# Rebalancing the layer-norm statistics between the Vector engine and GpSimd, a new start-up order, and smaller final routing groups

A Trainium2 kernel in raw Bass, reviewed for correctness before it was run.

## The reference

~~~python
import numpy as np
import jax
import jax.numpy as jnp
def _softmax(x, axis=-1):
    return jax.nn.softmax(x, axis=axis)
def _gelu(x):
    return jax.nn.gelu(x, approximate=True)
def _silu(x):
    return jax.nn.silu(x)
def _sigmoid(x):
    return jax.nn.sigmoid(x)
def _layernorm(x, axis=-1, eps=1e-05):
    m = jnp.mean(x, axis=axis, keepdims=True)
    v = jnp.var(x, axis=axis, keepdims=True)
    return (x - m) / jnp.sqrt(v + eps)
def _scatter_add(tgt, idx, src, axis=0):
    return tgt.at[idx].add(src)
def _segment_sum(src, seg, n):
    return jax.ops.segment_sum(src, seg, n)
kernel_name = 'mk_seq_preln_d1_jaxref_r8_c82277'
def setup_inputs(seed: int=0):
    np.random.seed(seed)
    _w = jnp.asarray
    def _L0_attn_setup():
        import jax, jax.numpy as jnp
        import numpy as np
        D_ATT_IN = 128
        NUM_HEADS = 16
        D_Q = 64
        D_V = 64
        D_MODEL = 128
        def _trunc_normal(key, shape, std):
            return jax.random.truncated_normal(key, -3.0, 3.0, shape, dtype=jnp.float32) * std
        key = jax.random.key(seed)
        k_x, k_q, k_k, k_v, k_o = jax.random.split(key, 5)
        def init_w(k, out_f, in_f):
            s = np.sqrt(2.0 / (in_f + out_f))
            return _trunc_normal(k, (out_f, in_f), s)
        return {'in_features': jax.random.normal(k_x, (4, 256, D_ATT_IN), dtype=jnp.float32), 'w_q': init_w(k_q, NUM_HEADS * D_Q, D_ATT_IN), 'w_k': init_w(k_k, NUM_HEADS * D_Q, D_ATT_IN), 'w_v': init_w(k_v, NUM_HEADS * D_V, D_ATT_IN), 'w_o': init_w(k_o, D_MODEL, NUM_HEADS * D_V)}
    _L0_attn_in = _L0_attn_setup()
    def _L0_ffn_setup():
        import jax, jax.numpy as jnp
        import numpy as np
        E, K, D, H = (8, 2, 128, 256)
        B, S = (1, 128)
        def _grouped_swiglu(x_sorted, counts, w1, w2, w3):
            if hasattr(jax.lax, 'ragged_dot'):
                gs = counts.astype(jnp.int32)
                h = jax.nn.silu(jax.lax.ragged_dot(x_sorted, w1, gs)) * jax.lax.ragged_dot(x_sorted, w3, gs)
                return jax.lax.ragged_dot(h, w2, gs)
            pos = jnp.arange(x_sorted.shape[0])
            eid = jnp.searchsorted(jnp.cumsum(counts), pos, side='right')
            out = jnp.zeros((x_sorted.shape[0], w2.shape[-1]), x_sorted.dtype)
            for e in range(w1.shape[0]):
                xm = jnp.where((eid == e)[:, None], x_sorted, 0.0)
                he = jax.nn.silu(xm @ w1[e]) * (xm @ w3[e])
                out = out + he @ w2[e]
            return out
        key = jax.random.key(seed)
        k0, k1, k2, k3, k4 = jax.random.split(key, 5)
        sD = 1.0 / np.sqrt(D)
        sH = 1.0 / np.sqrt(H)
        return {'hidden_states': jax.random.normal(k0, (B, S, D), jnp.float32), 'gate_w': jax.random.normal(k1, (E, D), jnp.float32) * sD, 'w1': jax.random.normal(k2, (E, D, H), jnp.float32) * sD, 'w2': jax.random.normal(k3, (E, H, D), jnp.float32) * sH, 'w3': jax.random.normal(k4, (E, D, H), jnp.float32) * sD}
    _L0_ffn_in = _L0_ffn_setup()
    _d = {'L0_attn_in_features': _L0_attn_in['in_features'], 'L0_attn_w_q': _L0_attn_in['w_q'], 'L0_attn_w_k': _L0_attn_in['w_k'], 'L0_attn_w_v': _L0_attn_in['w_v'], 'L0_attn_w_o': _L0_attn_in['w_o'], 'L0_ffn_gate_w': _L0_ffn_in['gate_w'], 'L0_ffn_w1': _L0_ffn_in['w1'], 'L0_ffn_w2': _L0_ffn_in['w2'], 'L0_ffn_w3': _L0_ffn_in['w3']}
    _x0 = _d['L0_attn_in_features']
    _d['L0_attn_in_features'] = jax.random.normal(jax.random.fold_in(jax.random.key(seed), 1), (4, 1024, 128), dtype=_x0.dtype)
    del _x0
    return _d
def reference(L0_attn_in_features, L0_attn_w_q, L0_attn_w_k, L0_attn_w_v, L0_attn_w_o, L0_ffn_gate_w, L0_ffn_w1, L0_ffn_w2, L0_ffn_w3):
    def _L0_attn_ref(in_features, w_q, w_k, w_v, w_o):
        import jax, jax.numpy as jnp
        import numpy as np
        D_ATT_IN = 128
        NUM_HEADS = 16
        D_Q = 64
        D_V = 64
        D_MODEL = 128
        def _trunc_normal(key, shape, std):
            return jax.random.truncated_normal(key, -3.0, 3.0, shape, dtype=jnp.float32) * std
        q = jnp.einsum('oi,bsi->bso', w_q, in_features)
        k = jnp.einsum('oi,bsi->bso', w_k, in_features)
        v = jnp.einsum('oi,bsi->bso', w_v, in_features)
        s = in_features.shape[-2]
        scores = jnp.einsum('bqd,bkd->bqk', q, k) / jnp.sqrt(jnp.asarray(k.shape[-1], q.dtype))
        causal = jnp.tril(jnp.ones((s, s), dtype=bool))
        scores = jnp.where(causal[None, :, :], scores, -jnp.inf)
        att = jax.nn.softmax(scores, axis=-1)
        ctx = jnp.einsum('bqk,bkd->bqd', att, v)
        return jnp.einsum('oi,bsi->bso', w_o, ctx)
    def _L0_ffn_ref(hidden_states, gate_w, w1, w2, w3):
        import jax, jax.numpy as jnp
        import numpy as np
        E, K, D, H = (8, 2, 128, 256)
        B, S = (1, 128)
        def _grouped_swiglu(x_sorted, counts, w1, w2, w3):
            if hasattr(jax.lax, 'ragged_dot'):
                gs = counts.astype(jnp.int32)
                h = jax.nn.silu(jax.lax.ragged_dot(x_sorted, w1, gs)) * jax.lax.ragged_dot(x_sorted, w3, gs)
                return jax.lax.ragged_dot(h, w2, gs)
            pos = jnp.arange(x_sorted.shape[0])
            eid = jnp.searchsorted(jnp.cumsum(counts), pos, side='right')
            out = jnp.zeros((x_sorted.shape[0], w2.shape[-1]), x_sorted.dtype)
            for e in range(w1.shape[0]):
                xm = jnp.where((eid == e)[:, None], x_sorted, 0.0)
                he = jax.nn.silu(xm @ w1[e]) * (xm @ w3[e])
                out = out + he @ w2[e]
            return out
        x = hidden_states.reshape(-1, D)
        N = x.shape[0]
        scores = jax.nn.softmax(x @ gate_w.T, axis=-1)
        top_scores, sel = jax.lax.top_k(scores, K)
        sel_flat = sel.T.reshape(-1)
        scores_flat = top_scores.T.reshape(-1)
        order = jnp.argsort(sel_flat, stable=True)
        tok_sorted = order % N
        scores_sorted = scores_flat[order]
        counts = jnp.bincount(sel_flat, length=E)
        x_sorted = x[tok_sorted]
        y = _grouped_swiglu(x_sorted, counts, w1, w2, w3)
        weighted = y * scores_sorted[:, None]
        out = jnp.zeros((N, D), x.dtype).at[tok_sorted].add(weighted)
        return out.reshape(hidden_states.shape)
    x = L0_attn_in_features
    x = x + _L0_attn_ref(_layernorm(x, axis=-1), L0_attn_w_q, L0_attn_w_k, L0_attn_w_v, L0_attn_w_o)
    x = x + _L0_ffn_ref(_layernorm(x, axis=-1), L0_ffn_gate_w, L0_ffn_w1, L0_ffn_w2, L0_ffn_w3)
    return x
_drawn_inputs = setup_inputs
def setup_inputs(seed=0):
    import zlib
    import numpy as np
    out = dict(_drawn_inputs(seed))
    spreads = {}
    factors = {}
    for name, (base, spread) in spreads.items():
        noise = np.random.default_rng([zlib.crc32(name.encode()), seed]).standard_normal(out[name].shape)
        drawn = base * np.exp(spread * noise) if base else spread * noise
        out[name] = jnp.asarray(drawn.astype(out[name].dtype))
    for name, factor in factors.items():
        out[name] = (out[name] * factor).astype(out[name].dtype)
    return out
~~~

## The kernel before

This version passed the check below.

Parts that the change does not touch are left out, as marked.

~~~python
from contextlib import ExitStack
import numpy as np
import concourse.bass as bass
from concourse import mybir
P = 128
B, S, D = 4, 1024, 128
E, H, K = 8, 256, 2
F_ATT = 1024
EPS = 1e-5
N_TOK = B * S
QT = S // P
PAIR = 2
NU = PAIR * QT
N_TILES = B * QT
FC = F_ATT // P
GROUPS = [(a, 4) for a in range(0, N_TILES - 8, 4)] + [(N_TILES - 8, 8)]
MOST = max(n for _, n in GROUPS)
NG = len(GROUPS)
HEAD, NEXT = 2, 4
ROWS_RING = 16
GROUPS_OF = {a + n: gr for gr, (a, n) in enumerate(GROUPS) for n in range(GROUPS[gr][1])}
ROW = D + 4
COL_DEST, COL_W = D, D + 1
STRETCH = N_TOK + P
LANES = 8
OUT_LANES = 2 * LANES
MOST_TILES = (K * N_TOK + E * (P - 1)) // P
NT = -(-MOST_TILES // LANES) * LANES
SPARE = NT - K * N_TOK // P
HALF = 4
ROWS_HALF = K * P * sum(n for _, n in GROUPS[:HALF + 1])
NT0 = (ROWS_HALF - E * (P - 1)) // P // LANES * LANES
LISTS = [(0, NT0), (NT0, NT)]
N_PARTS = 5
M0 = NT0 // LANES
XS_ROWS = E * STRETCH + SPARE * P
YB_ROWS = K * N_TOK + (E + SPARE) * P
MASK = -3.0e38
IN_RANGE = "counts add up to K * N_TOK, and the expert number of a list entry is clamped to E - 1"
PARTS = 2
WIDE = H // P * D
UP = PARTS * 2 * H // WIDE
LIST0 = 4
XT_LEAD, TV_LEAD, S_LEAD = 3, 2, 1
STAT1_LEAD, NORM1_LEAD, STAT1_GROUP = 9, 4, 4
PV_LAG, X1_LAG, NORM2_LAG, X2T_LAG, L_LAG, TOP_LAG = 1, 2, 3, 4, 5, 6
ROUTE_LAG, RANK_LAG, PLACE_LAG = 6, 7, 8
def build(nc, x, w_q, w_k, w_v, w_o, gate_w, w1, w2, w3, out):
    f32, bf16 = mybir.dt.float32, mybir.dt.bfloat16
    f32r = mybir.dt.float32r
    i32, u32 = mybir.dt.int32, mybir.dt.uint32
    ALU, ACT, AX = mybir.AluOpType, mybir.ActivationFunctionType, mybir.AxisListType
    ds = bass.ds
    xs = nc.dram_tensor("expert_rows", (XS_ROWS, ROW), f32, kind="Internal").ap()
    yb = nc.dram_tensor("choice_rows", (YB_ROWS, D), f32, kind="Internal").ap()
    ctx = ExitStack()
    with ctx:
        def sb(name, shape, dt=f32):
            return ctx.enter_context(nc.sbuf_tensor(name, shape, dt))
        def pb(name):
            return ctx.enter_context(nc.psum_tensor(name, [P, 512], f32))
        def sem(name):
            return ctx.enter_context(nc.semaphore(name))
        X = sb("X", [P, N_TILES, D])
        W13 = sb("W13", [P, E * PARTS * 2 * H], f32r)
        W13e = W13[:, :].rearrange("p (e s h) -> p e s h", e=E, s=PARTS)
        w2_sb = sb("w2_sb", [P, E * H // P * D])
        A_sb, M_sb = sb("A_sb", [P, P]), sb("M_sb", [P, P])
        gw_sb, gwT = sb("gw_sb", [E, D]), sb("gwT", [P, E])
        identf, identb = sb("identf", [P, P]), sb("identb", [P, P], bf16)
        maskb = sb("maskb", [P, P], bf16)
        before = sb("before", [P, P], bf16)
        onesb = sb("onesb", [P, P], bf16)
        halves = sb("halves", [P, STAT1_GROUP])
        iota8 = sb("iota8", [P, E])
        stretch0 = sb("stretch0", [P, E])
        dests = sb("dests", [P, B // PAIR, PAIR, QT, K])
        xn = sb("xn", [P, 4, D])
        XX = sb("XX", [P, N_TILES + 4, P])
        TL = sb("TL", [P, N_TILES + L_LAG + TV_LEAD, 2 * P + E])
        first = (NU + L_LAG + TV_LEAD) * (2 * P + E)
        TLf = TL[:, :, :].rearrange("p t c -> p (t c)")
        wq_sb, wk_sb, wo_sb, wv_sb = (TLf[:, first + n * F_ATT:first + (n + 1) * F_ATT] for n in range(4))
        wq_sb, wk_sb, wv_sb = (w.rearrange("p (c d) -> p c d", c=FC) for w in (wq_sb, wk_sb, wv_sb))
        Pr = sb("Pr", [P, 2, S])
        PT = sb("PT", [P, 2, S])
        woT = PT[:, 0, 0:FC * P].rearrange("p (c q) -> p c q", c=FC)
        negmax, rowsum, rinv = (sb(n, [P, N_TILES]) for n in ("negmax", "rowsum", "rinv"))
        bn1, bn2 = sb("bn1", [P, N_TILES, 6]), sb("bn2", [P, N_TILES, 6])
        mv1, mv2 = sb("mv1", [P, N_TILES, 2]), sb("mv2", [P, N_TILES, 2])
        ve1, ve2 = sb("ve1", [P, N_TILES]), sb("ve2", [P, N_TILES])
        rstd1, rstd2 = sb("rstd1", [P, N_TILES]), sb("rstd2", [P, N_TILES])
        rows = sb("rows", [P, ROWS_RING, K, ROW])
# ... lines 94 to 119 left out
        FIN = 4
        NF = N_TILES // FIN
        ZF = 4
        yf = XX[:, 0:ZF * K * FIN, :].rearrange("p (z k i) d -> p z k i d", z=ZF, k=K)
        pS = [ctx.enter_context(nc.psum_tensor(f"scores{i}", [P, 1024], f32)) for i in range(2)]
# ... lines 125 to 151 left out
        N_CONST, N_PADS, M_TILES = 6 + K, 10, NT // LANES
        def is_tile(u):
            return 0 <= u < N_TILES
        def blocks(u):
            return u % NU // PAIR + 1
        def keys_of(u):
# ... lines 158 to 179 left out
        LAST_SLOT = N_TILES - 1 + PLACE_LAG
        assert LAST_SLOT + 1 - N_TILES == LANES
        FIRST_STORE = N_TILES + 3
# ... lines 183 to 186 left out
        def _(sp):
            xv = x.rearrange("b (i p) d -> p b i d", p=P)
            Xv = X[:, :, :].rearrange("p (b i) d -> p b i d", b=B)
            for b in range(PAIR):
                sp.dma_start(Xv[:, b, 0:HEAD, :], xv[:, b, 0:HEAD, :]).then_inc(x_head, 16)
            sp.dma_start(wq_sb, w_q.rearrange("(p c) i -> p c i", p=P)).then_inc(wqk_in, 16)
            sp.dma_start(wk_sb, w_k.rearrange("(p c) i -> p c i", p=P)).then_inc(wqk_in, 16)
            for b in range(PAIR):
                sp.dma_start(Xv[:, b, HEAD:NEXT, :], xv[:, b, HEAD:NEXT, :]).then_inc(x_next, 16)
            sp.dma_start(wo_sb, w_o).then_inc(wo_in, 16)
            sp.dma_start(wv_sb, w_v.rearrange("(p c) i -> p c i", p=P)).then_inc(wv_in, 16)
            sp.dma_start(gw_sb[:, :], gate_w).then_inc(gw_in, 16)
            for b in range(PAIR):
                sp.dma_start(Xv[:, b, NEXT:QT, :], xv[:, b, NEXT:QT, :]).then_inc(x_mid, 16)
            for b in range(PAIR, B):
                sp.dma_start(Xv[:, b, :, :], xv[:, b, :, :]).then_inc(x_tail, 16)
            sp.dma_start(w2_sb[:, :].rearrange("p (e d) -> p e d", d=D),
                         w2.rearrange("e (t p) d -> p (e t) d", p=P)).then_inc(w_in, 16)
            for e in range(E):
# ... lines 206 to 208 left out
                sp.dma_start(w13_raw[:, e % 2, H:2 * H], w3[e]).then_inc(raw_in[e % 2], 16)
            sp.wait_ge(pads_rdy, N_PADS)
            sp.dma_start(xs[E * STRETCH:XS_ROWS, :].rearrange("(j p) c -> p j c", p=P),
                         padrows[:, E:, :]).then_inc(padded, 16)
# ... lines 213 to 222 left out
            def rows_of(groups):
                for gr in groups:
                    sp.wait_ge(scattered[gr], 16 * K * GROUPS[gr][1])
            rows_of(range(HALF + 1))
            sp.wait_ge(list_rdy, 1)
# ... lines 228 to 243 left out
            def fetch(c):
                for k in range(K):
                    sp.dma_start(yf[:, c % ZF, k, :, :], yv[:, k, c, :, :]).then_inc(yf_in[c % ZF], 16)
            for c in range(ZF):
                fetch(c)
            for c in range(ZF, NF):
                sp.wait_ge(sum1, c - ZF + 1)
                fetch(c)
            sp.wait_ge(out_done, 16 * NF)
        @block.gpsimd
        def _(pool):
            nc.gpsimd.memset(identf[:, :], 0.0).then_inc(const0, 1)
            pool.wait_ge(const0, 1)
            nc.gpsimd.affine_select(out=identf[:, :], in_=identf[:, :], compare_op=ALU.not_equal, fill=1.0,
                                    base=0, pattern=[[-1, P]], channel_multiplier=1).then_inc(ident_rdy, 1)
            nc.gpsimd.memset(halves[:, :], -0.5).then_inc(consts, 1)
            def rstd_1(u0):
                t = slice(u0, u0 + STAT1_GROUP)
                pool.wait_ge(mv1_rdy, u0 + STAT1_GROUP)
                nc.gpsimd.tensor_scalar_add(ve1[:, t], mv1[:, t, 1], EPS).then_inc(ve1_rdy, 1)
                pool.wait_ge(ve1_rdy, u0 // STAT1_GROUP + 1)
                nc.gpsimd.tensor_tensor(rstd1[:, t], ve1[:, t], halves[:, :], ALU.pow).then_inc(rstd1_rdy, 1)
            def rstd_2(u):
                pool.wait_ge(mv2_rdy, u + 1)
                nc.gpsimd.tensor_scalar_add(ve2[:, u:u + 1], mv2[:, u, 1:2], EPS).then_inc(ve2_rdy, 1)
                pool.wait_ge(ve2_rdy, u + 1)
                nc.gpsimd.tensor_tensor(rstd2[:, u:u + 1], ve2[:, u:u + 1], halves[:, 0:1],
                                        ALU.pow).then_inc(rstd2_rdy, 1)
            def more_constants():
                nc.gpsimd.memset(maskb[:, :], 0.0).then_inc(const0, 1)
                nc.gpsimd.memset(onesb[:, :], 1.0).then_inc(consts, 1)
                pool.wait_ge(const0, 2)
                pool.wait_ge(consts, 2)
                nc.gpsimd.affine_select(out=maskb[:, :], in_=maskb[:, :], compare_op=ALU.is_ge, fill=MASK,
                                        base=0, pattern=[[-1, P]], channel_multiplier=1).then_inc(consts, 1)
                nc.gpsimd.tensor_copy(identb[:, :], identf[:, :]).then_inc(consts, 1)
                nc.gpsimd.affine_select(out=before[:, :], in_=onesb[:, :], compare_op=ALU.is_gt, fill=0.0,
                                        base=0, pattern=[[1, P]], channel_multiplier=-1).then_inc(consts, 1)
                nc.gpsimd.memset(seen[:, 0, :], 0.0).then_inc(consts, 1)
                for k in range(K):
                    nc.gpsimd.iota(dests[:, :, :, :, k].rearrange("p a h (c i) -> p (a h c) i", i=FIN).bitcast(u32),
                                   [[FIN * P, NF], [1, FIN]],
                                   base=k * N_TOK, channel_multiplier=FIN).then_inc(consts, 1)
                nc.gpsimd.iota(iota8[:, :], [[1, E]], base=0, channel_multiplier=0,
                               allow_small_or_imprecise_dtypes=True).then_inc(pads_rdy, 1)
                nc.gpsimd.iota(stretch0[:, :], [[STRETCH, E]], base=0, channel_multiplier=0,
                               allow_small_or_imprecise_dtypes=True).then_inc(pads_rdy, 1)
                nc.gpsimd.iota(iotat[:, :], [[1, NT]], base=0, channel_multiplier=0,
                               allow_small_or_imprecise_dtypes=True).then_inc(pads_rdy, 1)
                nc.gpsimd.memset(zero8[:, :], 0.0).then_inc(pads_rdy, 1)
                nc.gpsimd.memset(cum[:, :, :], 0.0).then_inc(pads_rdy, 1)
                nc.gpsimd.memset(taken[:, :, :], 0.0).then_inc(pads_rdy, 1)
                nc.gpsimd.memset(wcol[:, 0:LIST0].bitcast(f32), 0.0).then_inc(pads_rdy, 1)
                nc.gpsimd.memset(rows[:, :, :, D:ROW], 0.0).then_inc(pads_rdy, 1)
                nc.gpsimd.memset(padrows[:, :, :], 0.0).then_inc(pads_rdy, 1)
                pool.wait_ge(pads_rdy, N_PADS - 1)
                nc.gpsimd.iota(padrows[:, :, COL_DEST].bitcast(u32), [[P, E + SPARE]], base=K * N_TOK,
                               channel_multiplier=1).then_inc(pads_rdy, 1)
            def scatter(gr, u, k):
                if (u, k) == (GROUPS[gr][0], 0):
                    pool.wait_ge(row_rdy, gr + 1)
                nc.gpsimd.indirect_dma_start(
                    xs, bass.IndirectOffsetOnAxis(ap=slots[:, u, k:k + 1], axis=0),
                    rows[:, u % ROWS_RING, k, :], None).then_inc(scattered[gr], 16)
            def store(r, q):
                pool.wait_ge(y_rdy, r * OUT_LANES + q + 1)
                if not isinstance(r, int):
                    pool.sem_inc(held, 1)
                nc.gpsimd.indirect_dma_start(
                    yb, bass.IndirectOffsetOnAxis(ap=ydest[:, q:q + 1], axis=0),
                    ysb[:, q, :], None).then_inc(y_out[q], 16)
            def split(e):
                pool.wait_ge(raw_in[e % 2], 32 * (e // 2 + 1))
                nc.gpsimd.tensor_copy(W13e[:, e, 0, :], w13_raw[:, e % 2, :]).then_inc(split_hi, 1)
                pool.wait_ge(split_hi, e + 1)
                nc.gpsimd.tensor_tensor(W13e[:, e, 1, :], w13_raw[:, e % 2, :], W13e[:, e, 0, :].bitcast(f32),
                                        ALU.subtract).then_inc(split_lo, 1)
            waiting, room = [], 0.0
            for s in range(-STAT1_LEAD, LAST_SLOT + 1):
                u = s + STAT1_LEAD
                if is_tile(u) and u % STAT1_GROUP == STAT1_GROUP - 1:
                    rstd_1(u - STAT1_GROUP + 1)
                if u == STAT1_GROUP - 1:
                    more_constants()
                if is_tile(s - X1_LAG):
                    rstd_2(s - X1_LAG)
                if s % 2 == 0 and 0 <= s < 2 * E:
                    split(s // 2)
                gr = group_at(s, PLACE_LAG)
                if gr is not None:
                    a, n = GROUPS[gr]
                    waiting += [(gr, v, k) for v in range(a, a + n) for k in range(K)]
                room = min(room + (0.55 * blocks(s) + 0.3 if is_tile(s) else 1.0 if s > 0 else 0.0), 3.0)
                while waiting and room >= 1:
                    scatter(*waiting.pop(0))
                    room -= 1
                if s >= FIRST_STORE:
                    store(0, s - FIRST_STORE)
            for t in range(LAST_SLOT + 1 - FIRST_STORE, NT0):
                store(t // OUT_LANES, t % OUT_LANES)
                for _ in range(min(2, len(waiting))):
                    scatter(*waiting.pop(0))
            with pool.Fori(NT0 // OUT_LANES, NT // OUT_LANES) as r:
                for q in range(OUT_LANES):
                    store(r, q)
            for q in range(NT % OUT_LANES):
                store(NT // OUT_LANES, q)
        @block.tensor
        def _(pe):
            mm = nc.tensor.matmul
            def mixed_read(s):
                if has_tl(s - 1):
                    pe.wait_ge(tl_ev, n_tl(s - 1))
                else:
                    wait(pe, xx_ev, n_xx(s - 1))
                gr = group_at(s - 1, RANK_LAG)
                if gr is not None:
                    pe.wait_ge(place_rdy, gr + 1)
            def transposes(s):
                if xx_apart(s):
                    wait(pe, xx_ev, n_xx(s - 2))
                else:
                    mixed_read(s)
                to = xx_bank(s)
                u, v = s + XT_LEAD, s - X2T_LAG
                if is_tile(u):
                    pe.wait_ge(xn_rdy, u + 1)
                    i = nc.tensor.transpose(to[:, 0:P], xn[:, u % 4, :], identf[:, :])
                if is_tile(v):
                    pe.wait_ge(x2_rdy, v + 1)
                    i = nc.tensor.transpose(to[:, P:2 * P], rows[:, v % ROWS_RING, 0, 0:D], identf[:, :])
                i.then_inc(xx_mm, 1)
            def scores(u):
                pe.wait_ge(tl_ev, n_tl(u - TV_LEAD))
                k0, w = keys_of(u)[0], blocks(u) * P
                for c in range(0, w, 512):
                    n = min(512, w - c) // P
                    first = k0 + PAIR * (c // P)
                    keys = XX[:, first:first + PAIR * (n - 1) + 1:PAIR, :]
                    mm(pS[u % 2][:, c:c + n * P], TL[:, u, 0:P], keys, start=True, stop=c + 512 < w)
                mm(pS[u % 2][:, w - P:w], identb[:, :], maskb[:, :], start=False, stop=True).then_inc(s_mm, 1)
            def projections(s):
                if xx_apart(s):
                    pe.wait_ge(xx_ev, n_xx(s - 1))
                    mixed_read(s)
                else:
                    pe.wait_ge(xx_ev, n_xx(s))
                    if not has_xx(s):
                        mixed_read(s)
                u, v = s + TV_LEAD, s - L_LAG
                if is_tile(u):
                    mm(pM[:, 0:P], A_sb[:, :], XX[:, u, :], start=True, stop=True)
                    i = mm(pM[:, P:2 * P], XX[:, u, :], M_sb[:, :], start=True, stop=True)
                if is_tile(v):
                    i = mm(pM[:, 2 * P:2 * P + E], XX[:, N_TILES + v % 4, :], gwT[:, :], start=True, stop=True)
# ... lines 399 to 408 left out
            def ranks(gr):
# ... lines 410 to 413 left out
                R_ = pM[:, 0:n * E].rearrange("p (a e) -> p a e", a=n)
# ... lines 415 to 437 left out
            for c in range(FC):
                nc.tensor.transpose(pT[c // 4][:, c % 4 * P:(c % 4 + 1) * P], wo_c[:, c, :],
                                    identf[:, :]).then_inc(woT_mm, 1)
            pe.wait_ge(gw_in, 16)
            nc.tensor.transpose(pO[:, 0:E], gw_sb[:, :], identf[0:E, 0:E]).then_inc(gwT_mm, 1)
            pe.wait_ge(wv_in, 16)
            pe.wait_ge(woT_rdy, 2)
            for c in range(FC):
                i = mm(pS[1][:, 0:P], wv_sb[:, c, :], woT[:, c, :], start=c == 0, stop=c == FC - 1)
            i.then_inc(M_mm, 1)
            transposes(1 - XT_LEAD)
            pe.wait_ge(A_rdy, 1)
            pe.wait_ge(M_rdy, 1)
            pe.wait_ge(gwT_rdy, 1)
            pe.wait_ge(consts, N_CONST)
            def turn_x(m, j):
                pe.wait_ge(xt_in[j], 16 * (m + 1))
# ... lines 455 to 545 left out
        def _(act):
# ... lines 547 to 558 left out
            def out_pt(u):
                for c in range(chunks(u + 1) - chunks(u)):
                    n = chunks(u) + c
                    w = (min(4 * c + 4, blocks(u)) - 4 * c) * P
                    act.wait_ge(pt_mm, n + 1)
                    copy(PT[:, u % 2, 4 * c * P:4 * c * P + w], pT[n % 2][:, 0:w], ACT.Copy).then_inc(pt_ev, 1)
            def exps(u):
                w = blocks(u) * P
                act.wait_ge(max_rdy, u + 1)
                copy(Pr[:, u % 2, 0:w], pS[u % 2][:, 0:w], ACT.Exp, bias=negmax[:, u:u + 1], scale=1.0,
                     accum_out=rowsum[:, u:u + 1]).then_inc(p_rdy, 1)
            def silu(m, j):
# ... lines 571 to 575 left out
            def exp_logits(gr):
                a, n = GROUPS[gr]
                act.wait_ge(dlog_rdy, gr + 1)
                copy(elog[:, a:a + n, :], dlog[:, a:a + n, :], ACT.Exp).then_inc(elog_rdy, 1)
            for s in range(-XT_LEAD, LAST_SLOT + 1):
                if s >= N_TILES:
                    silu(0, s - N_TILES)
# ... lines 583 to 586 left out
                if s == -XT_LEAD:
                    act.wait_ge(A_mm, 1)
                    copy(A_sb[:, :], pS[0][:, 0:P], ACT.Copy, scale=float(F_ATT) ** -0.5).then_inc(A_rdy, 1)
                    act.wait_ge(woT_mm, FC)
                    copy(woT[:, FC // 2:, :].rearrange("p c q -> p (c q)"), pT[1][:, :], ACT.Copy).then_inc(woT_rdy, 1)
                if has_tl(s):
                    out_tl(s)
                if is_tile(s):
                    out_pt(s)
                if is_tile(s + S_LEAD):
                    exps(s + S_LEAD)
                if group_at(s, ROUTE_LAG) is not None:
                    exp_logits(group_at(s, ROUTE_LAG))
            with act.Fori(1, M_TILES) as m:
                for j in range(LANES):
                    silu(m, j)
                    out_g(m + (j - 1) // LANES, (j - 1) % LANES)
            out_g(M_TILES - 1, LANES - 1)
            ov = out.rearrange("b (c i p) d -> (b c) p i d", c=NF // B, i=FIN)
            for c in range(NF):
                act.wait_ge(sum1, c + 1)
                act.dma_start(ov[c], X[:, c * FIN:(c + 1) * FIN, :]).then_inc(out_done, 16)
        @block.vector
        def _(dve):
            v = nc.vector
            def stats1(u):
                v.bn_stats(bn1[:, u, :], X[:, token_tile(u), :]).then_inc(bn1_rdy, 1)
            def aggregate1(u):
                dve.wait_ge(bn1_rdy, u + 1)
                v.bn_aggr(mv1[:, u, :], bn1[:, u, :]).then_inc(mv1_rdy, 1)
            def norm1(u):
                dve.wait_ge(rstd1_rdy, u // STAT1_GROUP + 1)
                wait(dve, xx_mm, n_xx(u - 4 - XT_LEAD) if u >= 4 else 0)
                v.tensor_scalar(xn[:, u % 4, :], X[:, token_tile(u), :], mv1[:, u, 0:1], rstd1[:, u:u + 1],
                                ALU.subtract, ALU.mult).then_inc(xn_rdy, 1)
            def maximum(u):
                dve.wait_ge(s_mm, u + 1)
                v.tensor_reduce(negmax[:, u:u + 1], pS[u % 2][:, 0:blocks(u) * P], AX.X, ALU.max,
                                negate=True).then_inc(max_rdy, 1)
            def inverse(u):
                dve.wait_ge(p_rdy, u + 1)
                v.reciprocal(rinv[:, u:u + 1], rowsum[:, u:u + 1]).then_inc(rinv_rdy, 1)
            def attend(u):
                dve.wait_ge(rinv_rdy, u + 1)
                dve.wait_ge(pv_mm, u + 1)
                v.scalar_tensor_tensor(out=X[:, token_tile(u), :], in0=pO[:, 0:D], scalar=rinv[:, u:u + 1],
                                       in1=X[:, token_tile(u), :], op0=ALU.mult, op1=ALU.add).then_inc(x1_rdy, 1)
            def stats2(u):
                dve.wait_ge(x1_rdy, u + 1)
                v.bn_stats(bn2[:, u, :], X[:, token_tile(u), :]).then_inc(bn2_rdy, 1)
            def aggregate2(u):
                dve.wait_ge(bn2_rdy, u + 1)
                v.bn_aggr(mv2[:, u, :], bn2[:, u, :]).then_inc(mv2_rdy, 1)
            def norm2(u):
                dve.wait_ge(rstd2_rdy, u + 1)
                gr = GROUPS_OF.get(u - ROWS_RING)
                if gr is not None and u - ROWS_RING == GROUPS[gr][0]:
                    dve.wait_ge(scattered[gr], 16 * K * GROUPS[gr][1])
                v.tensor_scalar(rows[:, u % ROWS_RING, :, 0:D],
                                X[:, token_tile(u):token_tile(u) + 1, :].to_broadcast([P, K, D]),
                                mv2[:, u, 0:1], rstd2[:, u:u + 1], ALU.subtract, ALU.mult).then_inc(x2_rdy, 1)
            def top_values(u):
                dve.wait_ge(tl_ev, n_tl(u + L_LAG))
                v.max(top[:, u, :], TL[:, u + L_LAG + TV_LEAD, 2 * P:]).then_inc(top_rdy, 1)
            def top_experts(u):
                dve.wait_ge(top_rdy, u + 1)
                v.max_index(topi[:, u, :], top[:, u, :], TL[:, u + L_LAG + TV_LEAD, 2 * P:]).then_inc(topi_rdy, 1)
            def route(gr):
                a, n = GROUPS[gr]
                t = slice(a, a + n)
                dve.wait_ge(topi_rdy, a + n)
                v.tensor_tensor(hot[:, t, :, :], topi[:, t, 0:K].unsqueeze(3).to_broadcast([P, n, K, E]),
# ... lines 659 to 662 left out
                dve.wait_ge(hot_rdy, gr + 1)
                v.tensor_tensor(chosen[:, t, :], hot[:, t, 0, :], hot[:, t, 1, :], ALU.add).then_inc(chosen_rdy, 1)
                dve.wait_ge(chosen_rdy, gr + 1)
                with nc.allow_low_precision("counts of at most 4"):
                    v.tensor_reduce(newc[:, gr, :], chosen[:, t, :].rearrange("p a e -> p e a"), AX.X,
                                    ALU.add).then_inc(newc_rdy, 1)
                dve.wait_ge(newc_rdy, gr + 1)
                v.tensor_tensor(seen[:, gr + 1, :], seen[:, gr, :], newc[:, gr, :], ALU.add).then_inc(seen_rdy, 1)
            def places(gr):
                a, n = GROUPS[gr]
                dve.wait_ge(rank_mm, gr + 1)
                if gr in (HALF, NG - 1):
                    link(v.tensor_copy(cnt[:, gr // (NG - 1), :], pM[0:1, n * E:(n + 1) * E]))
                v.tensor_tensor(place[:, a:a + n, :], pM[:, 0:n * E].rearrange("p (a e) -> p a e", a=n),
                                stretch0[:, :].unsqueeze(1).to_broadcast([P, n, E]), ALU.add).then_inc(place_rdy, 1)
            def place_rows(gr):
                a, n = GROUPS[gr]
                t = slice(a, a + n)
                r = slice(a % ROWS_RING, a % ROWS_RING + n)
                dve.wait_ge(place_rdy, gr + 1)
                v.tensor_tensor(picked[:, gr % 2, 0:n, :, :], hot[:, t, :, :],
                                place[:, t, :].unsqueeze(2).to_broadcast([P, n, K, E]),
                                ALU.mult).then_inc(picked_rdy, 1)
                dve.wait_ge(elog_rdy, gr + 1)
                v.tensor_reduce(esum[:, t], elog[:, t, :], AX.X, ALU.add).then_inc(esum_rdy, 1)
                for h in range(PAIR):
                    i0 = a % NU // PAIR
                    v.tensor_copy(rows[:, r.start + h:r.stop:PAIR, :, COL_DEST].bitcast(u32),
                                  dests[:, a // NU, h, i0:i0 + n // PAIR, :].bitcast(u32))
                dve.wait_ge(esum_rdy, gr + 1)
                v.reciprocal(einv[:, t], esum[:, t]).then_inc(einv_rdy, 1)
                dve.wait_ge(picked_rdy, gr + 1)
                with nc.allow_low_precision("row numbers, exact in float32"):
                    v.tensor_reduce(slots[:, t, :], picked[:, gr % 2, 0:n, :, :], AX.X, ALU.add)
                dve.wait_ge(einv_rdy, gr + 1)
                v.tensor_tensor(rows[:, r, :, COL_W], elog[:, t, 0:K], einv[:, t].unsqueeze(2).to_broadcast([P, n, K]),
# ... lines 699 to 704 left out
            def list_tiles(l, part):
                t0, t1 = LISTS[l]
                n, t = t1 - t0, slice(t0, t1)
                if part == 0:
                    if l == 1:
                        v.tensor_tensor(pad0[:, :], cnt[:, l, :], stretch0[0:1, :], ALU.add).then_inc(pad0_rdy, 1)
                    link(v.tensor_scalar(cnti[:, l, :], cnt[:, l, :], float(l * (P - 1)), None, ALU.add))
                    link(v.tensor_scalar(ntiles[:, l, :], cnti[:, l, :], P.bit_length() - 1, None, ALU.logical_shift_right))
                    link(v.tensor_copy(ntf[:, l, :], ntiles[:, l, :]))
                elif part == 1:
                    link(v.tensor_tensor(new[:, l, :], ntf[:, l, :], taken[:, l, 0:E], ALU.subtract))
                    link(v.tensor_tensor_scan(cum[:, l, 1:], new[:, l, :], zero8[:, :], 0.0, ALU.add, ALU.add))
                    if l == 0:
                        link(v.tensor_scalar(cum[:, l, 1:], cum[:, l, 1:], float(n), None, ALU.min))
                        link(v.tensor_tensor(taken[:, 1, 0:E], cum[:, l, 1:], cum[:, l, 0:E], ALU.subtract))
                elif part == 2:
                    held_by_list = taken[:, 1, 0:E] if l == 0 else new[:, l, :]
                    v.tensor_tensor(past[:, t, :], cum[:, l, 1:].unsqueeze(1).to_broadcast([1, n, E]),
                                    iotat[:, 0:n].unsqueeze(2).to_broadcast([1, n, E]), ALU.is_le)
# ... lines 724 to 727 left out
                elif part == 3:
                    v.tensor_reduce(e_of[:, t], past[:, t, :], AX.X, ALU.add)
                    link(v.tensor_reduce(s_of[:, t], pasts[:, t, :], AX.X, ALU.add))
                else:
                    v.tensor_scalar(wcol[:, LIST0 + t0:LIST0 + t1], e_of[:, t], float(E - 1), float(WIDE),
                                    ALU.min, ALU.mult)
                    link(v.scalar_tensor_tensor(out=i_of[:, t], in0=s_of[:, t], scalar=taken[:, l, 0:1],
                                                in1=iotat[:, 0:n], op0=ALU.add, op1=ALU.add))
                    link(v.tensor_scalar(r_of[:, t], i_of[:, t], float(P), None, ALU.mult))
                    v.scalar_tensor_tensor(out=row0[:, t], in0=e_of[:, t], scalar=float(STRETCH), in1=r_of[:, t],
                                           op0=ALU.mult, op1=ALU.add).then_inc(list_rdy, 1)
            def out_x(m, j):
                dve.wait_ge(xT_mm, m * LANES + j + 1)
# ... lines 741 to 749 left out
            def weighted(r, q):
                m, j = r * (OUT_LANES // LANES) + q // LANES, q % LANES
                if not isinstance(r, int) or r >= 1:
                    dve.wait_ge(y_out[q], 16 * r)
                v.tensor_copy(ydest[:, q:q + 1], xt[:, j, COL_DEST:COL_DEST + 1].bitcast(u32))
                dve.wait_ge(y_mm, m * LANES + j + 1)
                v.tensor_scalar(ysb[:, q, :], product_bank(m, j)[:, 0:D], xt[:, j, COL_W:COL_W + 1], None,
                                ALU.mult).then_inc(y_rdy, 1)
            def tile_step(r, q):
                def of(q):
                    return r * (OUT_LANES // LANES) + q // LANES, q % LANES
                more = not isinstance(r, int) or r * OUT_LANES + q + 2 < NT
                if more:
                    out_x(*of(q + 2))
                gated(*of(q))
                if q >= 2:
                    weighted(r, q - 2)
                if more:
                    rest_x(*of(q + 2))
            for s in range(-STAT1_LEAD, LAST_SLOT + 1):
                u1, u2 = s + STAT1_LEAD, s - X1_LAG
                if group_at(s, PLACE_LAG) is not None:
                    places(group_at(s, PLACE_LAG))
                if is_tile(u2):
                    inverse(u2)
                if is_tile(u1):
                    if u1 == 0:
                        dve.wait_ge(x_head, 32)
                    if u1 == HEAD * PAIR:
                        dve.wait_ge(x_next, 32)
                    if u1 == NEXT * PAIR:
                        dve.wait_ge(x_mid, 32)
                    if u1 == NU:
                        dve.wait_ge(x_tail, 32)
                    stats1(u1)
                if is_tile(u2):
                    attend(u2)
                if is_tile(u1):
                    aggregate1(u1)
                if is_tile(u2):
                    stats2(u2)
                if is_tile(s + NORM1_LEAD):
                    norm1(s + NORM1_LEAD)
                if is_tile(s + S_LEAD):
                    maximum(s + S_LEAD)
                if is_tile(u2):
                    aggregate2(u2)
                if is_tile(s - TOP_LAG):
                    top_values(s - TOP_LAG)
                if is_tile(s - NORM2_LAG):
                    norm2(s - NORM2_LAG)
                if is_tile(s - TOP_LAG):
                    top_experts(s - TOP_LAG)
                if s == -NORM1_LEAD:
                    dve.wait_ge(woT_mm, FC // 2)
                    v.tensor_copy(woT[:, 0:FC // 2, :].rearrange("p c q -> p (c q)"), pT[0][:, :]).then_inc(woT_rdy, 1)
                if s == 1 - NORM1_LEAD:
                    dve.wait_ge(gwT_mm, 1)
                    v.tensor_copy(gwT[:, :], pO[:, 0:E]).then_inc(gwT_rdy, 1)
                    dve.wait_ge(M_mm, 1)
                    v.tensor_copy(M_sb[:, :], pS[1][:, 0:P]).then_inc(M_rdy, 1)
                    dve.wait_ge(pads_rdy, N_PADS)
                if group_at(s, ROUTE_LAG) is not None:
                    route(group_at(s, ROUTE_LAG))
                if group_at(s, PLACE_LAG) is not None:
                    place_rows(group_at(s, PLACE_LAG))
                part = s - (GROUPS[HALF][0] + GROUPS[HALF][1] - 1 + PLACE_LAG)
                if 0 <= part < N_PARTS:
                    list_tiles(0, part)
                if s == N_TILES:
                    for j in range(2):
                        out_x(0, j)
                        rest_x(0, j)
                if s >= N_TILES:
                    tile_step(0, s - N_TILES)
            for t in range(LANES, OUT_LANES + 2):
                tile_step(0, t)
                if t % 2 == 0 and (t - LANES) // 2 < N_PARTS:
                    list_tiles(1, (t - LANES) // 2)
            with dve.Fori(1, (NT - 2) // OUT_LANES) as r:
# ... lines 830 to 836 left out
            for c in range(NF):
                Xc = X[:, c * FIN:(c + 1) * FIN, :]
                dve.wait_ge(yf_in[c % ZF], 16 * K * (c // ZF + 1))
                v.tensor_tensor(Xc, Xc, yf[:, c % ZF, 0, :, :], ALU.add).then_inc(sum0, 1)
                dve.wait_ge(sum0, c + 1)
                v.tensor_tensor(Xc, Xc, yf[:, c % ZF, 1, :, :], ALU.add).then_inc(sum1, 1)
_INS = ["L0_attn_in_features", "L0_attn_w_q", "L0_attn_w_k", "L0_attn_w_v", "L0_attn_w_o",
        "L0_ffn_gate_w", "L0_ffn_w1", "L0_ffn_w2", "L0_ffn_w3"]
_OUT = (B, S, D)
def kernel(**inputs):
# ... lines 847 to 850 left out
    for name in _INS:
        a = np.ascontiguousarray(inputs[name])
        arrays[name] = a
        args.append(nc.dram_tensor(name, a.shape, mybir.dt.from_np(a.dtype), kind="ExternalInput").ap())
    out = nc.dram_tensor("out", _OUT, mybir.dt.float32, kind="ExternalOutput").ap()
# ... lines 856 to 859 left out
~~~

## The change

The change shortens the start-up and the tail of the fused attention and mixture-of-experts kernel. The statistics of the first sixteen tiles run in batches before the main loop, and the epsilon add moves from GpSimd to the Vector engine, so GpSimd keeps only the power. The constants are split so that those the TensorEngine needs come before those only routing needs. The last routing group of eight tiles becomes groups of two and six, and weight splits and row scatters are issued sooner.

~~~diff
--- before.py
+++ after.py
@@ -12,9 +12,9 @@
 PAIR = 2
 NU = PAIR * QT
 N_TILES = B * QT
 FC = F_ATT // P
-GROUPS = [(a, 4) for a in range(0, N_TILES - 8, 4)] + [(N_TILES - 8, 8)]
+GROUPS = [(a, 4) for a in range(0, N_TILES - 8, 4)] + [(N_TILES - 8, 2), (N_TILES - 6, 6)]
 MOST = max(n for _, n in GROUPS)
 NG = len(GROUPS)
 HEAD, NEXT = 2, 4
 ROWS_RING = 16
@@ -41,9 +41,10 @@
 WIDE = H // P * D
 UP = PARTS * 2 * H // WIDE
 LIST0 = 4
 XT_LEAD, TV_LEAD, S_LEAD = 3, 2, 1
-STAT1_LEAD, NORM1_LEAD, STAT1_GROUP = 9, 4, 4
+STAT1_GROUP, STAT1_EARLY = 4, 16
+NORM1_LEAD = 4
 PV_LAG, X1_LAG, NORM2_LAG, X2T_LAG, L_LAG, TOP_LAG = 1, 2, 3, 4, 5, 6
 ROUTE_LAG, RANK_LAG, PLACE_LAG = 6, 7, 8
 def build(nc, x, w_q, w_k, w_v, w_o, gate_w, w1, w2, w3, out):
     f32, bf16 = mybir.dt.float32, mybir.dt.bfloat16
@@ -258,15 +259,11 @@
                                     base=0, pattern=[[-1, P]], channel_multiplier=1).then_inc(ident_rdy, 1)
             nc.gpsimd.memset(halves[:, :], -0.5).then_inc(consts, 1)
             def rstd_1(u0):
                 t = slice(u0, u0 + STAT1_GROUP)
-                pool.wait_ge(mv1_rdy, u0 + STAT1_GROUP)
-                nc.gpsimd.tensor_scalar_add(ve1[:, t], mv1[:, t, 1], EPS).then_inc(ve1_rdy, 1)
                 pool.wait_ge(ve1_rdy, u0 // STAT1_GROUP + 1)
                 nc.gpsimd.tensor_tensor(rstd1[:, t], ve1[:, t], halves[:, :], ALU.pow).then_inc(rstd1_rdy, 1)
             def rstd_2(u):
-                pool.wait_ge(mv2_rdy, u + 1)
-                nc.gpsimd.tensor_scalar_add(ve2[:, u:u + 1], mv2[:, u, 1:2], EPS).then_inc(ve2_rdy, 1)
                 pool.wait_ge(ve2_rdy, u + 1)
                 nc.gpsimd.tensor_tensor(rstd2[:, u:u + 1], ve2[:, u:u + 1], halves[:, 0:1],
                                         ALU.pow).then_inc(rstd2_rdy, 1)
             def more_constants():
@@ -283,8 +280,9 @@
                 for k in range(K):
                     nc.gpsimd.iota(dests[:, :, :, :, k].rearrange("p a h (c i) -> p (a h c) i", i=FIN).bitcast(u32),
                                    [[FIN * P, NF], [1, FIN]],
                                    base=k * N_TOK, channel_multiplier=FIN).then_inc(consts, 1)
+            def routing_constants():
                 nc.gpsimd.iota(iota8[:, :], [[1, E]], base=0, channel_multiplier=0,
                                allow_small_or_imprecise_dtypes=True).then_inc(pads_rdy, 1)
                 nc.gpsimd.iota(stretch0[:, :], [[STRETCH, E]], base=0, channel_multiplier=0,
                                allow_small_or_imprecise_dtypes=True).then_inc(pads_rdy, 1)
@@ -318,23 +316,27 @@
                 pool.wait_ge(split_hi, e + 1)
                 nc.gpsimd.tensor_tensor(W13e[:, e, 1, :], w13_raw[:, e % 2, :], W13e[:, e, 0, :].bitcast(f32),
                                         ALU.subtract).then_inc(split_lo, 1)
             waiting, room = [], 0.0
-            for s in range(-STAT1_LEAD, LAST_SLOT + 1):
-                u = s + STAT1_LEAD
+            pool.wait_ge(consts, 1)
+            rstd_1(0)
+            more_constants()
+            for u0 in range(STAT1_GROUP, STAT1_EARLY, STAT1_GROUP):
+                rstd_1(u0)
+            routing_constants()
+            for s in range(LAST_SLOT + 1):
+                u = s + STAT1_EARLY
                 if is_tile(u) and u % STAT1_GROUP == STAT1_GROUP - 1:
                     rstd_1(u - STAT1_GROUP + 1)
-                if u == STAT1_GROUP - 1:
-                    more_constants()
                 if is_tile(s - X1_LAG):
                     rstd_2(s - X1_LAG)
-                if s % 2 == 0 and 0 <= s < 2 * E:
-                    split(s // 2)
+                if s < E:
+                    split(s)
                 gr = group_at(s, PLACE_LAG)
                 if gr is not None:
                     a, n = GROUPS[gr]
                     waiting += [(gr, v, k) for v in range(a, a + n) for k in range(K)]
-                room = min(room + (0.55 * blocks(s) + 0.3 if is_tile(s) else 1.0 if s > 0 else 0.0), 3.0)
+                room = min(room + (0.6 * blocks(s) + 0.5 if is_tile(s) else 2.0), 4.0)
                 while waiting and room >= 1:
                     scatter(*waiting.pop(0))
                     room -= 1
                 if s >= FIRST_STORE:
@@ -613,8 +615,12 @@
                 v.bn_stats(bn1[:, u, :], X[:, token_tile(u), :]).then_inc(bn1_rdy, 1)
             def aggregate1(u):
                 dve.wait_ge(bn1_rdy, u + 1)
                 v.bn_aggr(mv1[:, u, :], bn1[:, u, :]).then_inc(mv1_rdy, 1)
+            def variance1(u0):
+                t = slice(u0, u0 + STAT1_GROUP)
+                dve.wait_ge(mv1_rdy, u0 + STAT1_GROUP)
+                v.tensor_scalar(ve1[:, t], mv1[:, t, 1], EPS, None, ALU.add).then_inc(ve1_rdy, 1)
             def norm1(u):
                 dve.wait_ge(rstd1_rdy, u // STAT1_GROUP + 1)
                 wait(dve, xx_mm, n_xx(u - 4 - XT_LEAD) if u >= 4 else 0)
                 v.tensor_scalar(xn[:, u % 4, :], X[:, token_tile(u), :], mv1[:, u, 0:1], rstd1[:, u:u + 1],
@@ -636,8 +642,11 @@
                 v.bn_stats(bn2[:, u, :], X[:, token_tile(u), :]).then_inc(bn2_rdy, 1)
             def aggregate2(u):
                 dve.wait_ge(bn2_rdy, u + 1)
                 v.bn_aggr(mv2[:, u, :], bn2[:, u, :]).then_inc(mv2_rdy, 1)
+            def variance2(u):
+                dve.wait_ge(mv2_rdy, u + 1)
+                v.tensor_scalar(ve2[:, u:u + 1], mv2[:, u, 1:2], EPS, None, ALU.add).then_inc(ve2_rdy, 1)
             def norm2(u):
                 dve.wait_ge(rstd2_rdy, u + 1)
                 gr = GROUPS_OF.get(u - ROWS_RING)
                 if gr is not None and u - ROWS_RING == GROUPS[gr][0]:
@@ -765,51 +774,64 @@
                 if q >= 2:
                     weighted(r, q - 2)
                 if more:
                     rest_x(*of(q + 2))
-            for s in range(-STAT1_LEAD, LAST_SLOT + 1):
-                u1, u2 = s + STAT1_LEAD, s - X1_LAG
+            def statistics(u0):
+                for u in range(u0, u0 + STAT1_GROUP):
+                    stats1(u)
+                for u in range(u0, u0 + STAT1_GROUP):
+                    aggregate1(u)
+                variance1(u0)
+            dve.wait_ge(x_head, 32)
+            statistics(0)
+            dve.wait_ge(x_next, 32)
+            statistics(STAT1_GROUP)
+            for u in range(2):
+                norm1(u)
+            dve.wait_ge(woT_mm, FC // 2)
+            v.tensor_copy(woT[:, 0:FC // 2, :].rearrange("p c q -> p (c q)"), pT[0][:, :]).then_inc(woT_rdy, 1)
+            dve.wait_ge(gwT_mm, 1)
+            v.tensor_copy(gwT[:, :], pO[:, 0:E]).then_inc(gwT_rdy, 1)
+            for u in range(2, NORM1_LEAD):
+                norm1(u)
+            dve.wait_ge(x_mid, 32)
+            statistics(2 * STAT1_GROUP)
+            statistics(3 * STAT1_GROUP)
+            dve.wait_ge(M_mm, 1)
+            v.tensor_copy(M_sb[:, :], pS[1][:, 0:P]).then_inc(M_rdy, 1)
+            dve.wait_ge(x_tail, 32)
+            for s in range(-S_LEAD, LAST_SLOT + 1):
+                u1, u2 = s + STAT1_EARLY, s - X1_LAG
+                if s == 0:
+                    dve.wait_ge(pads_rdy, N_PADS)
                 if group_at(s, PLACE_LAG) is not None:
                     places(group_at(s, PLACE_LAG))
                 if is_tile(u2):
                     inverse(u2)
-                if is_tile(u1):
-                    if u1 == 0:
-                        dve.wait_ge(x_head, 32)
-                    if u1 == HEAD * PAIR:
-                        dve.wait_ge(x_next, 32)
-                    if u1 == NEXT * PAIR:
-                        dve.wait_ge(x_mid, 32)
-                    if u1 == NU:
-                        dve.wait_ge(x_tail, 32)
+                if u1 >= STAT1_EARLY and is_tile(u1):
                     stats1(u1)
                 if is_tile(u2):
                     attend(u2)
-                if is_tile(u1):
+                if u1 >= STAT1_EARLY and is_tile(u1):
                     aggregate1(u1)
                 if is_tile(u2):
                     stats2(u2)
-                if is_tile(s + NORM1_LEAD):
+                if s >= 0 and is_tile(s + NORM1_LEAD):
                     norm1(s + NORM1_LEAD)
+                if is_tile(u2):
+                    aggregate2(u2)
                 if is_tile(s + S_LEAD):
                     maximum(s + S_LEAD)
+                if u1 >= STAT1_EARLY and is_tile(u1) and u1 % STAT1_GROUP == STAT1_GROUP - 1:
+                    variance1(u1 - STAT1_GROUP + 1)
                 if is_tile(u2):
-                    aggregate2(u2)
+                    variance2(u2)
                 if is_tile(s - TOP_LAG):
                     top_values(s - TOP_LAG)
                 if is_tile(s - NORM2_LAG):
                     norm2(s - NORM2_LAG)
                 if is_tile(s - TOP_LAG):
                     top_experts(s - TOP_LAG)
-                if s == -NORM1_LEAD:
-                    dve.wait_ge(woT_mm, FC // 2)
-                    v.tensor_copy(woT[:, 0:FC // 2, :].rearrange("p c q -> p (c q)"), pT[0][:, :]).then_inc(woT_rdy, 1)
-                if s == 1 - NORM1_LEAD:
-                    dve.wait_ge(gwT_mm, 1)
-                    v.tensor_copy(gwT[:, :], pO[:, 0:E]).then_inc(gwT_rdy, 1)
-                    dve.wait_ge(M_mm, 1)
-                    v.tensor_copy(M_sb[:, :], pS[1][:, 0:P]).then_inc(M_rdy, 1)
-                    dve.wait_ge(pads_rdy, N_PADS)
                 if group_at(s, ROUTE_LAG) is not None:
                     route(group_at(s, ROUTE_LAG))
                 if group_at(s, PLACE_LAG) is not None:
                     place_rows(group_at(s, PLACE_LAG))
~~~

## The check

The check is the build for the chip, then a run in the instruction-level simulator with its race detector on. The run must end, and the outputs must be finite and agree with the reference within bounds. The ways it can end:

A. it passes
B. a data race: two accesses to the same memory (SBUF, PSUM or DRAM) that nothing orders, a PSUM bank conflict among them
C. a semaphore race: a wait that different increments can meet, or an increment or clear that is not ordered with a wait and can change what the wait sees
D. deadlock or hang: instructions wait on each other for ever, whether the build finds the cycle, the simulator stops, or the run times out
E. NaN or inf turns up in an output or on the way
F. wrong values: finite, but they differ from the reference by more than the check allows
G. a read of memory that was never written or still holds another tile's data, or an access out of bounds
H. the build refuses the kernel: no space, an operand or instruction that the hardware rules do not allow, or a check of the builder such as low-precision accumulation
I. the chip stops the program with an error

## The review, before the run

**Epsilon and power hand-off.** `ve1` and `ve2` now have one writer, the Vector engine, and one reader, GpSimd.
- `variance1` waits `mv1_rdy >= u0 + STAT1_GROUP`, writes `ve1` and increments `ve1_rdy`. `rstd_1` waits `u0 // STAT1_GROUP + 1`.
- Both sides go through u0 = 0, 4, 8, 12, then 16, 20, 24, 28 at slots 3, 7, 11, 15. That is eight increments against eight waits, all from one engine.
- `variance2` waits `mv2_rdy` and increments `ve2_rdy` once per tile, and `rstd_2` follows in the same order.
- GpSimd's wait on its own `ve1_rdy` used to order the `halves` memset before its first read. The new `pool.wait_ge(consts, 1)` replaces it, and only that memset can meet it.
- `consts` still ends at 8 (`N_CONST`) and `pads_rdy` at 10.

**Input loads.** Tiles 0–3 follow `x_head`, 4–7 `x_next`, 8–15 `x_mid`, and 16 upward `x_tail`. Each wait is for 32, which is two DMAs. In the loop `u1 >= STAT1_EARLY` skips u1 = 15 at s = -1, so no tile is counted twice or missed.

**Start-up deadlock.**
- `norm1(0)` and `norm1(1)` need only `rstd_1(0)`, which needs `statistics(0)`.
- The Vector engine then waits `woT_mm >= 4` and `gwT_mm`. The TensorEngine signals both before it waits `woT_rdy`.
- `M_mm` needs both `woT` copies, and the Vector one is already issued. The TensorEngine stays stopped at `M_rdy`, so `pS[1]` is safe until copied.
- `norm1(0..3)` need no ring wait. `norm1(4)` runs at s = 0, as before.
- The later `pads_rdy` wait at s = 0 still precedes `norm2` at slot 2 and the first use, `route` at slot 9. GpSimd reaches those constants after `rstd_1(12)`, whose input comes before the Vector loop.

**Groups.** NG is now 8 and the last starts are 24 and 26.
- The ring slices are 8:10 and 10:16, inside `ROWS_RING`.
- The `dests` slices are 4:5 and 5:8, inside QT.
- `gr // (NG - 1)` gives 0 for group 4 and 1 for group 7. `HALF`, `NT0` = 32 and `NT` = 72 are unchanged.
- `route(6)` and `place_rows(5)` now share slot 31. They use separate `hot` rows and semaphores, and `picked` alternates by `gr % 2`.

**Scatter ring.** `norm2(16)`, `(20)`, `(24)` and `(28)` at slots 18, 22, 26 and 30 wait for groups 0–3. With the new `room`, group 0 drains at slot 12, group 1 at 19, group 2 at 22 and group 3 at 25. Group 4 is done by slot 28, before the first expert tile needs list 0. Group 7 has 12 scatters: four at slot 39 and eight within the next four stores. Those stores need list 0 only.

**Weight split.** `split(s)` for s = 0..7 keeps the order of `raw_in` and `split_hi`, so counts do not change.

**Least trusted place.** Group 6 is ranked at slot 32, the first expert slot. The rank matmul shares `pM` with the logits, so it must follow ScalarE's `out_tl(32)`. ScalarE runs `silu(0, 0)` earlier in that slot, so the TensorEngine must issue the first up-projection before ranking. That part of its loop is not shown.

The visible code points the safe way. On the non-apart branch `projections` waits `xx_ev` for `n_xx(s)`. ScalarE appears to do that evacuation after `silu`, so the old order would already have hung if the up-projection came later. The `if not has_xx(s)` clause matters only at slot 36, which suggests the tail is on that branch. At slot 33 `mixed_read` waits `place_rdy >= 7`. `places(6)` supplies it at the head of the Vector engine's slot 33, needing only ranks from slot 32.

**Numerics and shapes.** The epsilon add stays float32. `mv1[:, t, 1]` and `ve1[:, t]` are both [128, 4]. Rank columns shrink to 56 of 512.

Chances: A 0.85, B 0.04, C 0.01, D 0.06, E 0.005, F 0.01, G 0.01, H 0.01, I 0.005.
Forecast: A.

## The result

The version passed the check. It also gave the right result on a Trainium2 chip.

## An earlier try

An earlier version of this change failed with a data race:

~~~text
RaceCondition: Single-core race (core 0)
READ(halves) without proper synchronization with prior op WRITE(halves) which is Pool instruction #8, but this READ is only synchronized with Pool instructions through #5.
Prior Instruction I-509 :  PL Memset out=[dt.float32@halves_set:[[4, 128], [1, 4]]] mode=Const constant=3204448256  update:S[consts]++1
Current Instruction I-511 :  PL TensorTensor wait:S[ve1_rdy]>=1 out=[dt.float32@rstd1_set:[[32, 128], [1, 4]]] in=[dt.float32@ve1_set:[[32, 128], [1, 4]], dt.float32@halves_set:[[4, 128], [1, 4]]] op=AluOpType.pow  update:S[rstd1_rdy]++1
~~~

From that version to this one:

~~~diff
--- before.py
+++ after.py
@@ -311,18 +311,19 @@
                     yb, bass.IndirectOffsetOnAxis(ap=ydest[:, q:q + 1], axis=0),
                     ysb[:, q, :], None).then_inc(y_out[q], 16)
             def split(e):
                 pool.wait_ge(raw_in[e % 2], 32 * (e // 2 + 1))
                 nc.gpsimd.tensor_copy(W13e[:, e, 0, :], w13_raw[:, e % 2, :]).then_inc(split_hi, 1)
                 pool.wait_ge(split_hi, e + 1)
                 nc.gpsimd.tensor_tensor(W13e[:, e, 1, :], w13_raw[:, e % 2, :], W13e[:, e, 0, :].bitcast(f32),
                                         ALU.subtract).then_inc(split_lo, 1)
             waiting, room = [], 0.0
+            pool.wait_ge(consts, 1)
             rstd_1(0)
             more_constants()
             for u0 in range(STAT1_GROUP, STAT1_EARLY, STAT1_GROUP):
                 rstd_1(u0)
             routing_constants()
             for s in range(LAST_SLOT + 1):
                 u = s + STAT1_EARLY
                 if is_tile(u) and u % STAT1_GROUP == STAT1_GROUP - 1:
                     rstd_1(u - STAT1_GROUP + 1)
~~~

## Which parts matter

Each of these was run through the same check:

- the change without its part at lines 262 to 268 (from `pool.wait_ge(mv1_rdy, u0 + STAT1_GROUP)`) of the kernel before: failed with a data race ("RaceCondition: Single-core race (core 0) / WRITE(ve1) without proper synchronization with prior op WRITE(ve1) which is DVE instruction #9, but this WRITE is only synchronized with DVE instructions through #8. / Prior Instruction I-4169 : DVE TensorScalarPtr wait:S[mv1_rdy]>=4 out=[dt.float32@ve1_set:[[32, 128], [1, 4]]] in=[dt.float32@mv1_set+1:[[64, 128], [2, 4]], 0.00001] op0=AluOpType.add reverse0=False op1=AluOpType.bypass reverse1=False apply_transpose=False is_tensor_scalar_addr=False is_scalar_tensor_tensor=False is_tensor_tensor_scan=False negate")
- the change without its part at lines 787 to 811 (from `if is_tile(u1):`) of the kernel before: failed with a data race ("RaceCondition: Single-core race (core 0) / WRITE(mv1) without proper synchronization with prior op READ(mv1) which is DVE instruction #42, but this WRITE is only synchronized with DVE instructions through #41. / Prior Instruction I-4145 : DVE TensorScalarPtr wait:S[mv1_rdy]>=16 out=[dt.float32@ve1_set+12:[[32, 128], [1, 4]]] in=[dt.float32@mv1_set+25:[[64, 128], [2, 4]], 0.00001] op0=AluOpType.add reverse0=False op1=AluOpType.bypass reverse1=False apply_transpose=False is_tensor_scalar_addr=False is_scalar_tensor_tensor=False is_tensor_tensor_scan=False ")

## Why

**`halves`, decided by a run.** GpSimd writes it with `nc.gpsimd.memset(halves[:, :], -0.5).then_inc(consts, 1)` and reads it in the `ALU.pow` of `rstd_1`.

In the kernel before, `pool.wait_ge(ve1_rdy, ...)` waited for GpSimd's own epsilon add. That add follows the memset in GpSimd's order, so the wait also covered the memset. The wait stays, but `variance1` on the Vector engine now meets it, and nothing in `statistics(0)` depends on the memset.

The earlier try lacked only `pool.wait_ge(consts, 1)` and failed with "READ(halves) without proper synchronization". With the line added, the version passes. Only the memset can meet that wait, because the next increment of `consts` is in `more_constants()`, later in the same stream.

**`ve1` and `ve2`, one writer each.** Leaving GpSimd's adds in place gave two writers of `ve1`.

The count fits the report. In `statistics(0)` the four `stats1` are Vector instructions 1–4, the four `aggregate1` are 5–8, and `variance1(0)` is 9. GpSimd's `mv1_rdy >= 4` reaches only 8, so its write was unordered with instruction 9. Removing the add from GpSimd and adding it to the Vector engine must therefore go together. The run stopped at `ve1`, so the same slip on `ve2` is not run.

**The seam between preamble and loop.** The loop starts at s = -1, where `u1 = s + STAT1_EARLY` is 15, a tile already done in `statistics(12)`. The guard `if u1 >= STAT1_EARLY and is_tile(u1):` skips it.

With lines 787 to 811 left as before, the guard on `stats1` stayed but that on `aggregate1` was lost. `aggregate1(15)` then rewrote `mv1` with nothing ordering it after the read by `variance1(12)`.

The count fits again:
- two batches make 18 instructions;
- `norm1(0)` and `norm1(1)` make 20;
- the `woT` and `gwT` copies make 22;
- `norm1(2)` and `norm1(3)` make 24;
- two more batches make 42, and the last of these is `variance1(12)`.

Leaving that part out also drops the guard on `norm1` and the loop's calls of `variance1` and `variance2`. The run stopped before any of those could show; alone they are not run.

**Start-up order, read from the code.**
- Besides GpSimd's own `halves` memset, `rstd_1(0)` needs only `statistics(0)`, which needs only `x_head`.
- `more_constants()` follows at once and completes `consts` at 8, for which the TensorEngine waits.
- On the Vector engine the `woT` copy comes before `dve.wait_ge(M_mm, 1)`, and the product behind `M_mm` needs that copy. Swapping those two would close a cycle. That swap is not run.

**Groups.** The last starts are 24 and 26, so NG is 8. `gr // (NG - 1)` still gives 0 at `HALF` and 1 for the last group, so both columns of `cnt` are filled. NT0 stays 32.

**Not settled.** Group 6 ends at tile 25, so it is ranked at slot 32 and placed at slot 33, among the first expert tiles. Before, the last group was ranked at slot 38. The passing run shows that this works, but no run isolates it, and part of the TensorEngine's loop is left out. Nor does any run separate the new `room` numbers or `split(s)`.

## On a chip

The stated run on a Trainium2 chip gave the right result, so the simulator pass is confirmed for that run; no timing is shown. The PSUM page of the Trainium skill (PSUM — Partial Sum Buffer) says that a bank collision arises when two engines access one bank and quadrant at the same time, so one good run does not prove the ordering by itself. Whether the earlier try would have gone wrong on a chip is not shown.

## The review in hindsight

The forecast was right. The deciding step was "GpSimd's wait on its own `ve1_rdy` used to order the `halves` memset before its first read. The new `pool.wait_ge(consts, 1)` replaces it". The earlier try failed on exactly that read. The review also closed the seam, with "`u1 >= STAT1_EARLY` skips u1 = 15 at s = -1", and named one writer and one reader for `ve1`. Both runs with a part left out failed at those two places.

There is a real slip in the arithmetic. The review puts `norm2(16)`, `(20)`, `(24)` and `(28)` "at slots 18, 22, 26 and 30" and the first `norm2` at slot 2. `NORM2_LAG` is 3, so they run at slots 19, 23, 27 and 31, and the first at slot 3. The slip is harmless: the true slots leave one more slot after the scatters, and the `pads_rdy` wait at s = 0 still comes first.

The place it trusted least, the ranks of group 6 at slot 32, held. Its argument there was partly an inference about lines left out, and it said so.

## What to carry to other kernels

When an instruction moves to another engine, list everything its semaphore ordered on the old engine. A wait on the increment of an engine's own compute instruction may also be what orders that engine's earlier writes, as here, and that cover is lost when another engine makes the increment, unless that increment itself comes after those writes. When the first trips of a loop become a preamble, work out the index at the loop's first trip and check that no tile is done twice: here one repeated `aggregate1` was a race with the preamble's last read of `mv1`. Take the old writer out in the same step as the new one goes in.
